# A change to a kernel

A Trainium2 kernel in Tile for eight cores. Each change is traced through the code before it is run; then its result is given, and at the end why.

## The reference

~~~python
import numpy as np
import jax
import jax.numpy as jnp
def _softmax(x, axis=-1):
    return jax.nn.softmax(x, axis=axis)
def _gelu(x):
    return jax.nn.gelu(x, approximate=True)
def _silu(x):
    return jax.nn.silu(x)
def _sigmoid(x):
    return jax.nn.sigmoid(x)
def _layernorm(x, axis=-1, eps=1e-5):
    m = jnp.mean(x, axis=axis, keepdims=True)
    v = jnp.var(x, axis=axis, keepdims=True)
    return (x - m) / jnp.sqrt(v + eps)
def _scatter_add(tgt, idx, src, axis=0):
    return tgt.at[idx].add(src)
def _segment_sum(src, seg, n):
    return jax.ops.segment_sum(src, seg, n)
kernel_name = 'mk_adj_preln_d2_adj_128_f04f2d'
def setup_float32(seed: int = 0):
    np.random.seed(seed)
    _w = jnp.asarray
    def _rec_inputs():
        import jax
        import jax.numpy as jnp
        _gk = jax.random.key(0)
        x = -0.000929 + 1 * jax.random.normal(jax.random.fold_in(_gk, 1), (8192, 128), jnp.float32)
        _w = (1.0 + jnp.arange(8192, dtype=jnp.float32)) ** -0.5
        _w = _w / _w.mean()
        _pij = jnp.clip(0.000976562 * _w[:, None] * _w[None, :], 0.0, 1.0)
        _a = jax.random.uniform(jax.random.fold_in(_gk, 2), (8192, 8192)) < _pij
        _a = jnp.logical_or(_a, jnp.eye(8192, dtype=bool))
        _af = _a.astype(jnp.float32)
        adj = _af
        return x, adj
    x, adj = _rec_inputs()
    def _L0_gnn_setup():
        import jax, jax.numpy as jnp
        import numpy as np
        N, DIN, DOUT = (8192, 128, 128)
        NEG = -9000000000000000.0
        ALPHA = 0.2
        key = jax.random.key(0)
        kx, ka, kw, ks, kr = jax.random.split(key, 5)
        X = jax.random.normal(kx, (N, DIN), dtype=jnp.float32)
        A = (jax.random.uniform(ka, (N, N)) < 0.01).astype(jnp.float32)
        A = A.at[jnp.arange(N), jnp.arange(N)].set(1.0)
        lim_w = float(np.sqrt(6.0 / (DIN + DOUT)))
        W = jax.random.uniform(kw, (DOUT, DIN), jnp.float32, -lim_w, lim_w)
        b = jnp.zeros((DOUT,), jnp.float32)
        lim_a = float(np.sqrt(6.0 / (DOUT + 1)))
        a_s = jax.random.uniform(ks, (DOUT, 1), jnp.float32, -lim_a, lim_a)
        a_r = jax.random.uniform(kr, (DOUT, 1), jnp.float32, -lim_a, lim_a)
        return {'X': X, 'A': A, 'W': W, 'b': b, 'a_s': a_s, 'a_r': a_r}
    _L0_gnn_all = _L0_gnn_setup()
    _L0_gnn_in = {k: v for k, v in _L0_gnn_all.items() if k in ('W', 'b', 'a_s', 'a_r', )}
    del _L0_gnn_all
    def _L1_gnn_setup():
        import jax, jax.numpy as jnp
        import numpy as np
        N = 8192
        F_IN = 128
        F_OUT = 128
        BLOCK = 64
        def _graph_pool(out, adj):
            neg = jnp.asarray(jnp.finfo(out.dtype).min, out.dtype)
            def body(_, adj_blk):
                masked = jnp.where(adj_blk[:, :, None] != 0, out[None, :, :], neg)
                return (None, jnp.max(masked, axis=1))
            _, blocks = jax.lax.scan(body, None, adj.reshape(N // BLOCK, BLOCK, N))
            return blocks.reshape(N, out.shape[-1])
        key = jax.random.key(0)
        k_in, k_adj, k_w, k_b = jax.random.split(key, 4)
        x = jax.random.normal(k_in, (N, F_IN), dtype=jnp.float32)
        adj = (jax.random.uniform(k_adj, (N, N)) < 0.01).astype(jnp.float32)
        adj = adj.at[jnp.arange(N), jnp.arange(N)].set(1.0)
        stdv = 1.0 / np.sqrt(F_OUT)
        weight = jax.random.uniform(k_w, (F_IN, F_OUT), minval=-stdv, maxval=stdv, dtype=jnp.float32)
        bias = jax.random.uniform(k_b, (F_OUT,), minval=-stdv, maxval=stdv, dtype=jnp.float32)
        return {'input': x, 'adj': adj, 'weight': weight, 'bias': bias}
    _L1_gnn_all = _L1_gnn_setup()
    _L1_gnn_in = {k: v for k, v in _L1_gnn_all.items() if k in ('weight', 'bias', )}
    del _L1_gnn_all
    return {
        "x": x,
        "adj": adj,
        "L0_gnn_W": _L0_gnn_in["W"],
        "L0_gnn_b": _L0_gnn_in["b"],
        "L0_gnn_a_s": _L0_gnn_in["a_s"],
        "L0_gnn_a_r": _L0_gnn_in["a_r"],
        "L1_gnn_weight": _L1_gnn_in["weight"],
        "L1_gnn_bias": _L1_gnn_in["bias"],
    }
def reference_float32(x, adj, L0_gnn_W, L0_gnn_b, L0_gnn_a_s, L0_gnn_a_r, L1_gnn_weight, L1_gnn_bias):
    import jax
    import jax.numpy as jnp
    def _L0_gnn_ref(X, A, W, b, a_s, a_r):
        import jax, jax.numpy as jnp
        import numpy as np
        N, DIN, DOUT = (8192, 128, 128)
        NEG = -9000000000000000.0
        ALPHA = 0.2
        H = X @ W.T + b
        s = H @ a_s
        r = H @ a_r
        e = jax.nn.leaky_relu(A * s + A * r.T, negative_slope=ALPHA)
        masked = jnp.where(A > 0, e, NEG)
        att = jax.nn.softmax(masked, axis=1)
        H_out = att @ H
        return H_out
    def _L1_gnn_ref(input, adj, weight, bias):
        import jax, jax.numpy as jnp
        import numpy as np
        N = 8192
        F_IN = 128
        F_OUT = 128
        BLOCK = 64
        def _graph_pool(out, adj):
            neg = jnp.asarray(jnp.finfo(out.dtype).min, out.dtype)
            def body(_, adj_blk):
                masked = jnp.where(adj_blk[:, :, None] != 0, out[None, :, :], neg)
                return (None, jnp.max(masked, axis=1))
            _, blocks = jax.lax.scan(body, None, adj.reshape(N // BLOCK, BLOCK, N))
            return blocks.reshape(N, out.shape[-1])
        h = input @ weight
        out = jnp.maximum(adj @ h + bias, 0.0)
        return _graph_pool(out, adj)
    h = jnp.maximum(_layernorm(x, axis=-1), 0.0)
    x = x + _L0_gnn_ref(h, adj, L0_gnn_W, L0_gnn_b, L0_gnn_a_s, L0_gnn_a_r)
    h = jnp.maximum(_layernorm(x, axis=-1), 0.0)
    x = x + _L1_gnn_ref(h, adj, L1_gnn_weight, L1_gnn_bias)
    return x
_drawn_inputs = setup_float32
def setup_float32(seed=0):
    import zlib
    import numpy as np
    out = dict(_drawn_inputs(seed))
    spreads = {'L0_gnn_b': (0.0, 0.1)}
    factors = {'L0_gnn_a_s': 36.547, 'L1_gnn_bias': 28.415}
    for name, (base, spread) in spreads.items():
        noise = np.random.default_rng([zlib.crc32(name.encode()), seed]).standard_normal(out[name].shape)
        drawn = base * np.exp(spread * noise) if base else spread * noise
        out[name] = jnp.asarray(drawn.astype(out[name].dtype))
    for name, factor in factors.items():
        out[name] = (out[name] * factor).astype(out[name].dtype)
    return out
def setup_inputs():
    return {k: jnp.asarray(v).astype(jnp.bfloat16) for k, v in setup_float32(0).items()}
def reference(**inputs):
    out = reference_float32(**{k: v.astype(jnp.float32) for k, v in inputs.items()})
    return jax.tree.map(lambda v: v.astype(jnp.bfloat16), out)
~~~

## The kernel

This version passes the check below. Parts that the changes do not touch are left out, as marked.

~~~python
from contextlib import ExitStack, nullcontext
import numpy as np
import concourse.bass as bass
from concourse import mybir
from concourse.kernels.custom_comms.mesh import tile_mesh_allgather_device
DT = mybir.dt
BF, F32, I32, U32 = DT.bfloat16, DT.float32, DT.int32, DT.uint32
ALU = mybir.AluOpType
AF = mybir.ActivationFunctionType
AX = mybir.AxisListType
PSUM = bass.MemoryType.PSUM
N, D, NC = 8192, 128, 8
HW = 132
GROUPS = [list(range(8))]
VT = [
# ... lines 16 to 32 left out
EARLY = (1, 2)
PIECES = {1: 0, 3: 2, 5: 4, 6: 6, 7: 7}
KP = 48
# ... lines 36 to 45 left out
def kernel(tc, ins, outs):
# ... lines 47 to 55 left out
    def gather_columns(dst, src):
        tile_mesh_allgather_device(tc, dst, src, "R (k a) t d -> S (a R) k t d", sizes={"k": 8, "a": 16},
                                   replica_groups=GROUPS)
    with ExitStack() as es:
        cst = es.enter_context(tc.tile_pool(name="cst", bufs=1))
        wk = es.enter_context(tc.tile_pool(name="wkX", bufs=1))
        psm = es.enter_context(tc.tile_pool(name="psm", bufs=1, space=PSUM))
        pab = es.enter_context(tc.tile_pool(name="pab", bufs=2, space=PSUM))
        pkw = es.enter_context(tc.tile_pool(name="pkw", bufs=2, space=PSUM))
        esb = es.enter_context(ExitStack())
        big = esb.enter_context(tc.tile_pool(name="big", bufs=1))
        at = [big.tile([128, 4, 64, 128], BF, name=f"at{h}") for h in range(2)]
        esA = esb.enter_context(ExitStack())
        pw = esA.enter_context(tc.tile_pool(name="wkA", bufs=1))
        W = pw.tile([128, D], BF, name="W")
        nc.sync.dma_start(W[:], ins["L0_gnn_W"][:, :])
        asr = pw.tile([128, 3], BF, name="asr")
        nc.sync.dma_start(asr[:, 0:1], ins["L0_gnn_a_s"][:, :])
        nc.sync.dma_start(asr[:, 1:2], ins["L0_gnn_a_r"][:, :])
        nc.sync.dma_start(asr[:, 2:3], ins["L0_gnn_b"][:].unsqueeze(1))
        xo = pw.tile([128, 8, D], BF, name="xo")
        nc.sync.dma_start(xo[:], x_c[bass.ds(pid, 1), :, :].rearrange("c (t p) d -> p (c t) d", p=128))
        W1 = cst.tile([128, D], BF, name="W1")
        nc.sync.dma_start(W1[:], ins["L1_gnn_weight"][:, :])
        bia = cst.tile([128, 1], BF, name="bia")
        nc.sync.dma_start(bia[:], ins["L1_gnn_bias"][:].unsqueeze(1))
        nat = at[1][:, 3, :, :].rearrange("p a b -> p (a b)")
        def transpose_rows(t):
            nc.sync.dma_start_transpose(
                at[t // 4][:, t % 4, :, :], adj_c[bass.ds(pid, 1), t * 128:(t + 1) * 128, :].rearrange("c a j -> (c a) j"))
        nc.sync.dma_start(nat, adj_c[bass.ds(pid, 1), 0:128, :].rearrange("c a j -> (c a) j"))
        for t in EARLY:
            transpose_rows(t)
        idf = pw.tile([128, 128], F32, name="idf")
        nc.vector.memset(idf[:], 1.0)
        nc.gpsimd.affine_select(idf[:], idf[:], pattern=[[-1, 128]], compare_op=ALU.is_equal, fill=0.0,
# ... lines 92 to 99 stand in the diff
        nc.vector.memset(half[:, 0:1], -0.5)
        nc.vector.memset(half[:, 1:2], 0.5)
        neg1 = cst.tile([128, 1], F32, name="neg1")
        nc.vector.memset(neg1[:], -1.0)
        pint = cst.tile([128, 1], I32, name="pint")
        nc.gpsimd.iota(pint[:], pattern=[[0, 1]], base=0, channel_multiplier=1)
        iri = pw.tile([128, 256], I32, name="iri", bufs=1)
# ... lines 107 to 112 stand in the diff
        nc.scalar.copy(Wx[:, 0:128], wtp[:])
        up = psm.tile([128, 2], F32, name="up", tag="sm")
        nc.tensor.matmul(up[:], lhsT=W[:], rhs=asr[:, 0:2], start=True, stop=True)
        us = cst.tile([128, 1], F32, name="us")
        nc.vector.tensor_copy(us[:], up[:, 0:1])
        ur = cst.tile([128, 1], F32, name="ur")
        nc.vector.tensor_copy(ur[:], up[:, 1:2])
        nc.vector.tensor_copy(Wx[:, 128:129], up[:, 1:2])
        bx = cst.tile([1, 129], BF, name="bx")
        bp = psm.tile([1, 128], F32, name="bp", tag="sm")
        nc.tensor.matmul(bp[:], lhsT=asr[:, 2:3], rhs=idb[:], start=True, stop=True)
        nc.vector.tensor_copy(bx[:, 0:128], bp[:])
        cr3 = cst.tile([128, 3], F32, name="cr3")
        asf = cst.tile([128, 3], F32, name="asf")
        nc.vector.tensor_copy(asf[:], asr[:])
        nc.vector.tensor_scalar(cr3[:, 0:2], asf[:, 0:2], asf[:, 2:3], None, ALU.mult)
# ... lines 129 to 135 left out
        nc.vector.tensor_scalar(c3[:, 3:4], c3[:, 2:3], 128.0 * 1.02, None, ALU.mult)
        nc.gpsimd.tensor_tensor(c3[:, 3:4], c3[:, 3:4], half[:, 1:2], ALU.pow)
        nR = cst.tile([128, 4], F32, name="nR")
        nc.vector.tensor_scalar(nR[:, 0:1], c3[:, 3:4], c3[:, 1:2], -1.0, ALU.add, ALU.mult)
        nc.vector.tensor_scalar(nR[:, 1:2], nR[:, 0:1], 0.2, None, ALU.mult)
        nc.vector.tensor_scalar(nR[:, 2:3], nR[:, 0:1], 0.8, None, ALU.mult)
# ... lines 142 to 150 left out
        for v, row in enumerate(VT):
            nc.gpsimd.memset(lim[:, 0, v:v + 1], 128.0 * row[6])
            nc.gpsimd.memset(lim[:, 1, v:v + 1], 128.0 * row[7])
        badi = cst.tile([128, 1], I32, name="badi")
        def layernorm(pool, src, dst, nt):
# ... lines 156 to 162 left out
            nc.vector.tensor_scalar(rs[:], mv[:, :, 1], 1e-5, None, ALU.add)
            nc.gpsimd.tensor_tensor(rs[:], rs[:], half[:, 0:1].to_broadcast([128, nt]), ALU.pow)
            for t in range(nt):
                nc.vector.tensor_scalar(dst[:, t, :], src[:, t, :], mv[:, t, 0:1], rs[:, t:t + 1],
                                        ALU.subtract, ALU.mult)
        x2 = cst.tile([128, 8, D], F32, name="x2")
        nc.scalar.copy(x2[:], xo[:])
        hs = pw.tile([128, 8, HW], BF, name="hs")
        nc.vector.memset(hs[:, :, 128:132], 0.0)
        qr = pw.tile([128, 8, 2], F32, name="qr")
        e_own = cst.tile([128, 8], BF, name="e_own")
        e_bc = cst.tile([128, 128], BF, name="e_bc")
        for g in range(0, 8, 4):
            ho = pw.tile([128, 4, D], F32, name="ho", tag="ho", bufs=2)
            layernorm(pw, xo[:, g:g + 4, :], ho, 4)
            hp_ = pab.tile([128, 4, 128], F32, name="hp_", tag="b")
            for t in range(4):
                nc.tensor.transpose(hp_[:, t, :], ho[:, t, :], idf[:])
            hoB = pw.tile([128, 4, 128], BF, name="hoB", tag="hoB", bufs=2)
            nc.scalar.activation(hoB[:], hp_[:], AF.Relu)
            hoT = pw.tile([128, 4, 128], F32, name="hoT", tag="hoT", bufs=2)
            nc.vector.tensor_scalar(hoT[:], hp_[:], 0.0, None, ALU.max)
            for i in range(0, 4, 2):
                hp = pab.tile([128, 2, 129], F32, name="hp", tag="a")
                for j in range(2):
                    nc.tensor.matmul(hp[:, j, :], lhsT=hoB[:, i + j, :], rhs=Wx[:], start=True, stop=False)
                    nc.tensor.matmul(hp[:, j, :], lhsT=onesb[0:1, :], rhs=bx[:], start=False, stop=True)
                t = g + i
                nc.scalar.activation(qr[:, t:t + 2, 0:1], hp[:, :, 128:129], AF.Exp, bias=nR[:, 1:2], scale=0.2)
                nc.scalar.activation(hs[:, t:t + 2, 129:130], hp[:, :, 128:129], AF.Exp, bias=nR[:, 2:3], scale=0.8)
                for j in range(2):
                    nc.vector.tensor_scalar(hs[:, t + j, 0:128], hp[:, j, 0:128], qr[:, t + j, 0:1], None, ALU.mult)
                nc.vector.tensor_copy(hs[:, t:t + 2, 128:129], qr[:, t:t + 2, 0:1])
            if g == 0:
                sp = psm.tile([128, 128], F32, name="sp", tag="sm")
                nc.tensor.matmul(sp[:], lhsT=us[:].to_broadcast([128, 128]), rhs=hoT[:, 0, :], start=True, stop=True)
                zz = pw.tile([128, 128], F32, name="zz", tag="zz")
                nc.vector.tensor_scalar(zz[:], sp[:], nR[:, 3:4], 60.0, ALU.add, ALU.min)
                nc.scalar.activation(e_bc[:], zz[:], AF.Exp, scale=0.8)
            spo = psm.tile([128, 4], F32, name="spo", tag="sm")
            for t in range(4):
                nc.tensor.matmul(spo[:, t:t + 1], lhsT=hoT[:, t, :], rhs=us[:], start=True, stop=True)
# ... lines 205 to 284 stand in the diff
        rho = wl.tile([128, 8, 8], F32, name="rho")
        nc.scalar.copy(rho[:], Hs[:, :, :, 129])
        h2o = wl.tile([128, 8, D], BF, name="h2o", tag="ho")
        wb = wk.tile([128, 1024], BF, name="wb")
        def add_pos(ps, us, S):
            k, n = 16 // S, len(range(64)[us])
            nc.tensor.matmul(ps, lhsT=onesb[0:1, :], rhs=phi[:, us, :].to_broadcast([1, n, k]), start=True, stop=False)
            nc.tensor.matmul(ps, lhsT=onesb[0:1, :], rhs=plo[:, :, ::S].to_broadcast([1, n, k]), start=False, stop=False)
        def pack(t, h, pos):
            kw = pkw.tile([128, 512], F32, name="kw", tag="kw")
            if pos:
                add_pos(kw[:], slice(h, 64, 2), 1)
            for u in range(32):
                nc.tensor.matmul(kw[:, u * 16:u * 16 + 16], lhsT=at[t // 4][:, t % 4, 2 * u + h, :], rhs=pk[:],
                                 start=not pos, stop=(not pos) or u == 31)
            return kw
# ... lines 301 to 308 left out
        def slots(v, kws):
            t, r0, n, S, Wk, K, lo, hi = VT[v]
            F = 1024 // S
            Wn = Wk or F
            ki = wk.tile([128, Wn, 1], I32, name="ki", tag="ki", bufs=2)
            if Wk:
                ws = wk.tile([128, Wk], F32, name="ws", tag="ws", bufs=2)
                n = Wk // len(kws)
                for h, kw in enumerate(kws):
                    wrk = wk.tile([128, F // len(kws)], F32, name="mr", tag="mrw", bufs=2)
                    top8s(kw(), F // len(kws), n, ws[:, h * n:(h + 1) * n], wrk[:])
# ... lines 320 to 323 left out
            bits = wk.tile([128, Wn, 8], I32, name="bits", tag="bits", bufs=1)
            nc.vector.tensor_tensor(bits[:], ki[:].to_broadcast([128, Wn, 8]), maskc[:].to_broadcast([128, Wn, 8]),
                                    ALU.bitwise_and)
            kp = wk.tile([128, Wn, 1], I32, name="kp", tag="kp", bufs=2)
            nc.vector.tensor_scalar(kp[:], ki[:], 8191, None, ALU.bitwise_and)
            kf = wk.tile([128, Wn, 1], F32, name="kf", tag="kf", bufs=2)
            if S == 1:
                nc.vector.tensor_copy(kf[:], kp[:])
            else:
                nc.vector.tensor_scalar(kf[:], kp[:], hub[v][1][:, 0:1], None, ALU.add)
            tv = wk.tile([128, Wn, 8], F32, name="tv", tag="tv", bufs=1)
            nc.vector.tensor_tensor(tv[:], kf[:].to_broadcast([128, Wn, 8]), tb[:].to_broadcast([128, Wn, 8]), ALU.add)
            kk = wk.tile([128, Wn, 8], F32, name="kk", tag="kk", bufs=2)
            nc.vector.scalar_tensor_tensor(kk[:], bits[:], 1.0, tv[:], ALU.min, ALU.mult)
            vs = wk.tile([128, K], F32, name="vs", tag="vs", bufs=2)
            top8s(kk[:].rearrange("p w b -> p (w b)"), Wn * 8, K, vs[:], None)
            nc.vector.tensor_copy(ovf[:, 5 * v + 2:5 * v + 3], vs[:, K - 1:K])
            return vs
        hub = {}
# ... lines 343 to 359 stand in the diff
            nb = hi - lo
            cnt = wk.tile([128, 1], F32, name="cnt", tag="cnt", bufs=2)
            valid = wk.tile([128, K], F32, name="valid", tag="valid", bufs=2)
            nc.vector.tensor_scalar(valid[:], vs[:], 0.0, 0.0, ALU.is_gt, ALU.add, accum_out=cnt[:])
            cb = wk.tile([128, 1], BF, name="cb", tag="cb", bufs=2)
# ... lines 365 to 372 stand in the diff
            else:
                nc.vector.tensor_scalar(off, op[:], offs[:, v - 1, 3:4], None, ALU.add)
            ti = wk.tile([128, 3, K], I32, name="ti", tag="ti", bufs=2)
            nc.vector.tensor_scalar(ti[:, 0, :], vs[:], -1.0, 0.0, ALU.add, ALU.max)
            nc.vector.tensor_scalar(ti[:, 1, :], ti[:, 0, :], 31, None, ALU.bitwise_and)
            nc.vector.tensor_scalar(ti[:, 2, :], ti[:, 0, :], 5, None, ALU.logical_shift_right)
            Vc = wk.tile([128, 4, K], BF, name="Vc", tag="Vc", bufs=2)
            nc.vector.tensor_copy(Vc[:, 0, :], ti[:, 2, :])
            fl = wk.tile([128, K], F32, name="fl", tag="fl", bufs=2)
            f2 = wk.tile([128, K], F32, name="f2", tag="f2", bufs=2)
            if S == 1:
                nc.vector.tensor_tensor(fl[:], ti[:, 1, :], firstc[:, 0:K], ALU.add)
                nc.vector.tensor_scalar(f2[:], iof1[:, 0:K], cnt[:], None, ALU.is_equal)
            else:
                d = wk.tile([128, 2], F32, name="d", tag="d", bufs=2)
                nc.vector.tensor_scalar(d[:], off[:, 1:3], off[:, 0:1], None, ALU.subtract)
                nc.vector.tensor_scalar(fl[:], iof[:, 0:K], d[:, 0:1], 32.0, ALU.is_equal, ALU.mult)
                nc.vector.tensor_add(fl[:], fl[:], ti[:, 1, :])
                nc.vector.tensor_scalar(f2[:], iof1[:, 0:K], d[:, 1:2], None, ALU.is_equal)
            nc.vector.scalar_tensor_tensor(Vc[:, 1, :], f2[:], 64.0, fl[:], ALU.mult, ALU.add)
            nc.vector.tensor_copy(Vc[:, 2, :], (prow if S == 1 else hub[v][2])[:].to_broadcast([128, K]))
# ... lines 394 to 397 left out
            pi = wk.tile([128, 2, K], I32, name="pi", tag="pi", bufs=2)
            nc.vector.tensor_scalar(pi[:, 0, :], iof[:, 0:K], off[:, 0:1], None, ALU.add)
            nc.vector.tensor_scalar(pi[:, 1, :], pi[:, 0, :], 7, None, ALU.logical_shift_right)
            bk = wk.tile([128, K, 1], BF, name="bk", tag="bk", bufs=2)
            nc.vector.scalar_tensor_tensor(bk[:, :, 0], pi[:, 1, :], float(1 - lo), valid[:], ALU.add, ALU.mult)
            om = wk.tile([128, 1], I32, name="om", tag="om", bufs=2)
            nc.vector.tensor_scalar(om[:], pi[:, 0, 0:1], 127, None, ALU.bitwise_and)
            omf = wk.tile([128, 1], F32, name="omf", tag="omf", bufs=2)
            nc.vector.tensor_copy(omf[:], om[:])
            Z = wk.tile([128, KP + 128], BF, name="Z", tag="Z", bufs=2)
            nc.vector.tensor_scalar(Z[:], zi[:], omf[:], None, ALU.is_equal)
            bo = wk.tile([128, 1, nb, K], BF, name="bo", tag="bo")
            nc.vector.tensor_tensor(bo[:, 0], bk[:].rearrange("p k o -> p o k").to_broadcast([128, nb, K]),
                                    iob1[:, :, 0:nb].rearrange("p o b -> p b o").to_broadcast([128, nb, K]), ALU.is_equal)
            rh = wk.tile([128, nv, nb, K], BF, name="rh", tag="rh")
            spread = nc.vector.tensor_tensor(rh[:], bo[:].to_broadcast([128, nv, nb, K]),
                                    Vc[:, 0:nv, :].unsqueeze(2).to_broadcast([128, nv, nb, K]), ALU.mult)
            if first:
                nc.tensor.matmul(E[:], lhsT=zb[:, 0:128], rhs=zb[:, 0:nv * NB[t]], start=True, stop=False)
            with behind(QUEUE.get((t, "edges"))):
                for k in range(K):
                    placed = nc.tensor.matmul(E[:, :, lo:hi], lhsT=Z[:, KP - k:KP - k + 128], rhs=rh[:, :, :, k],
# ... lines 420 to 434 left out
        def unpack(g):
            a = co[g[0]]
            n = sum(NB[t] for t in g)
            lo = wk.tile([128, 3, n], I32, name="lo", tag="lo", bufs=1)
            nc.vector.tensor_copy(lo[:, 0, :], EE[:, 1, a:a + n])
            nc.vector.tensor_scalar(lo[:, 1, :], lo[:, 0, :], 31, None, ALU.bitwise_and)
            nc.vector.scalar_tensor_tensor(idxa[:, a:a + n], EE[:, 0, a:a + n], 32.0, lo[:, 1, :], ALU.mult, ALU.add)
            nc.vector.tensor_scalar(lo[:, 2, :], lo[:, 0, :], 32, None, ALU.bitwise_and)
            nc.vector.tensor_scalar(nsta[:, a:a + n], lo[:, 2, :], 0.0, None, ALU.is_equal)
            nc.vector.tensor_scalar(lsta[:, a:a + n], lo[:, 0, :], 64.0, None, ALU.is_ge)
        acc = {}
        packed = {}
# ... lines 447 to 450 left out
        def extract(v, between=None):
            t, r0, n, S, Wk, K, lo, hi = VT[v]
            F = 1024 // S
            if S == 1:
                kws = packed.pop(t) if t in packed else [lambda h=h: pack(t, h, True)[:] for h in range(2)]
            else:
                if v == 0:
                    for h in range(2):
                        nc.scalar.copy(wb[:].rearrange("p (u h l) -> p h u l", h=2, l=16)[:, h],
                                       pack(0, h, False)[:].rearrange("p (u l) -> p u l", l=16))
                make_hub(v)
                def hubwords():
                    kw = pkw.tile([128, 512], F32, name="kwh", tag="kw")
                    add_pos(kw[:, 0:F], slice(0, 64), S)
                    wv = wb[:].rearrange("p (w s) -> p s w", s=S)
                    for s in range(S):
                        nc.tensor.matmul(kw[:, 0:F], lhsT=hub[v][0][:, S - s:S - s + 128], rhs=wv[:, s, :],
                                         start=False, stop=s == S - 1)
                    return kw[:, 0:F]
# ... lines 470 to 475 left out
            if S == 1 and t < 7:
                with behind(QUEUE.get((t + 1, "words"))):
                    ahead = [pack(t + 1, h, True)[:] for h in range(2)]
                packed[t + 1] = [lambda kw=kw: kw for kw in ahead]
# ... lines 480 to 488 left out
        def layer1(part, h2s, halves):
            for m, t in enumerate(PARTS[part]):
                for k in range(8):
                    for i in halves:
                        nc.tensor.matmul(o1p[i][:], lhsT=h2s[:, k, m, :], rhs=at[i][:, :, 8 * t + k, :],
                                         start=t == 0 and k == 0, stop=t == 7 and k == 7)
        def layer0_dense():
            num = pab.tile([128, 129], F32, name="num", tag="b")
            for j0 in range(0, 64, 4):
# ... lines 498 to 502 left out
                nc.gpsimd.tensor_tensor(wt[:], T[:], at[0][:, 0, j0:j0 + 4, :], ALU.mult)
                for jt in range(j0, j0 + 4):
                    Hj = Hs[:, jt % 8, jt // 8, 0:129]
                    nc.tensor.matmul(num[:], lhsT=at[0][:, 0, jt, :], rhs=Hj, start=jt == 0, stop=False)
# ... lines 507 to 510 left out
        def residual(t, num):
# ... lines 512 to 514 left out
            nc.scalar.copy(sums[part][:, t - part[0], :], num[:])
        def layer0_sparse(t):
            nb = NB[t]
            num = pab.tile([128, 129], F32, name="nums", tag="a")
            for b0 in range(0, nb, 4):
                g = min(4, nb - b0)
                G = wl.tile([128, 4, HW], BF, name="G", tag="G", bufs=6)
                for b in range(b0, b0 + g):
                    Gb = G[:, b - b0, :]
                    oh = wl.tile([128, 128], BF, name="oh", tag="oh", bufs=14)
                    nc.vector.tensor_scalar(oh[:], iorow[:], rid[t][:, b:b + 1], None, ALU.is_equal)
                    nc.gpsimd.indirect_dma_start(
                        out=Gb, out_offset=None, in_=htab[:, :],
                        in_offset=bass.IndirectOffsetOnAxis(ap=idx[t][:, b:b + 1], axis=0))
# ... lines 529 to 536 left out
        def finish0(part, h2s):
# ... lines 538 to 540 left out
            for t in range(n):
                nc.vector.scalar_tensor_tensor(x2[:, a + t, :], sums[PARTS[part]][:, t, 0:128], rd[:, t, :], x2[:, a + t, :],
                                               ALU.mult, ALU.add)
            hb = wl.tile([128, n, D], BF, name="hb", tag="o1o")
            layernorm(wl, x2[:, a:a + n, :], hb, n)
            for c in range(0, n, 4):
                g = min(4, n - c)
                hop = pab.tile([128, 4, 128], BF, name="hop2", tag="a")
                for t in range(g):
                    nc.tensor.transpose(hop[:, t, :], hb[:, c + t, :], idb[:])
                hT = wl.tile([128, 4, 128], BF, name="hT", tag="hT")
                nc.scalar.activation(hT[:, 0:g, :], hop[:, 0:g, :], AF.Relu)
                h2p = pab.tile([128, 4, 128], F32, name="h2p", tag="a")
                for t in range(g):
                    nc.tensor.matmul(h2p[:, t, :], lhsT=hT[:, t, :], rhs=W1[:], start=True, stop=True)
                nc.scalar.copy(h2o[:, a + c:a + c + g, :], h2p[:, 0:g, :])
            gather_columns(h2s, h2o[:, a:a + n, :])
        def general(ws):
            idg = ws.tile([128, 128], F32, name="idg")
            nc.vector.tensor_copy(idg[:], idb[:])
# ... lines 561 to 567 left out
            for t in range(8):
                ho = ws.tile([128, 1, D], F32, name="ho", tag="ho")
                layernorm(ws, xs[:, t:t + 1, :], ho, 1)
                hop = pab.tile([128, 128], F32, name="hop", tag="a")
# ... lines 572 to 576 left out
                hp = pab.tile([128, 128], F32, name="hp", tag="a")
                nc.tensor.matmul(hp[:], lhsT=hoB[:], rhs=Wx[:, 0:128], start=True, stop=False)
                nc.tensor.matmul(hp[:], lhsT=onesb[0:1, :], rhs=bx[:, 0:128], start=False, stop=True)
                nc.scalar.copy(hg[:, t, 0:128], hp[:])
                sp = pab.tile([128, 128], F32, name="sp", tag="b")
                nc.tensor.matmul(sp[:], lhsT=us[:].to_broadcast([128, 128]), rhs=hoT[:], start=True, stop=True)
                nc.vector.tensor_scalar(s_bc[:, t, :], sp[:], c3[:, 0:1], None, ALU.add)
                so = pab.tile([128, 2], F32, name="so", tag="b")
                nc.tensor.matmul(so[:, 0:1], lhsT=hoT[:], rhs=us[:], start=True, stop=True)
                nc.tensor.matmul(so[:, 1:2], lhsT=hoT[:], rhs=ur[:], start=True, stop=True)
                nc.vector.tensor_scalar(s_own[:, t:t + 1], so[:, 0:1], c3[:, 0:1], None, ALU.add)
                r1 = ws.tile([128, 1], F32, name="r1", tag="r1")
                nc.vector.tensor_scalar(r1[:], so[:, 1:2], c3[:, 1:2], None, ALU.add)
# ... lines 590 to 594 left out
            nc.vector.tensor_tensor(ra[:], Hg[:, :, :, 128], Hg[:, :, :, 129], ALU.add)
            nc.vector.memset(Hg[:, :, :, 128:129], 1.0)
            csp = psm.tile([128, 129], F32, name="csp", tag="sm")
            for jt in range(64):
                nc.tensor.matmul(csp[:], lhsT=onesb[:], rhs=Hg[:, jt % 8, jt // 8, 0:129], start=jt == 0, stop=jt == 63)
# ... lines 600 to 603 left out
            for t in range(8):
                mx = ws.tile([128, 128], F32, name="mx", tag="mx")
                nc.vector.memset(mx[:], -3e30)
                def masked(jt):
                    a = ws.tile([128, 128], F32, name="a", tag="a", bufs=2)
                    nc.vector.tensor_scalar(a[:], at[t // 4][:, t % 4, jt, :], -1.0, 1e30, ALU.add, ALU.mult)
                    return a
                for jt in range(64):
                    a = masked(jt)
                    nc.vector.scalar_tensor_tensor(mx[:], a[:], ra[:, jt % 8, jt // 8:jt // 8 + 1], mx[:], ALU.add, ALU.max)
                mT = pab.tile([128, 128], F32, name="mT", tag="a")
                nc.tensor.transpose(mT[:], mx[:], idg[:])
                mr = ws.tile([128, 3], F32, name="mr_", tag="mr_")
                nc.vector.reduce_max(mr[:, 0:1], mT[:], axis=AX.X)
                nc.vector.tensor_scalar(em[:, t:t + 1], mr[:, 0:1], -1e29, None, ALU.is_lt)
                nc.vector.tensor_scalar(mr[:, 0:1], mr[:, 0:1], s_own[:, t:t + 1], None, ALU.add)
                nc.vector.tensor_scalar(mr[:, 1:2], mr[:, 0:1], 0.2, None, ALU.mult)
# ... lines 621 to 623 left out
                mbp = pab.tile([128, 128], F32, name="mbp", tag="a")
                nc.tensor.transpose(mbp[:], mb[:], idg[:])
                nc.vector.tensor_copy(mb[:], mbp[:])
                num = pab.tile([128, 129], F32, name="numg", tag="b")
                for jt in range(64):
                    a = masked(jt)
                    z = ws.tile([128, 128], F32, name="z", tag="z", bufs=2)
                    nc.vector.tensor_scalar(z[:], s_bc[:, t, :], ra[:, jt % 8, jt // 8:jt // 8 + 1], None, ALU.add)
                    nc.vector.scalar_tensor_tensor(z[:], z[:], 0.2, z[:], ALU.mult, ALU.max)
                    nc.vector.tensor_sub(z[:], z[:], mb[:])
                    nc.vector.tensor_tensor(z[:], z[:], a[:], ALU.add)
# ... lines 635 to 637 left out
                    nc.vector.tensor_tensor(p[:], z[:], at[t // 4][:, t % 4, jt, :], ALU.mult)
                    nc.tensor.matmul(num[:], lhsT=p[:], rhs=Hg[:, jt % 8, jt // 8, 0:129], start=jt == 0, stop=jt == 63)
                nm = ws.tile([128, 129], F32, name="nm", tag="nm")
                nc.vector.scalar_tensor_tensor(nm[:], cs[:], em[:, t:t + 1], num[:], ALU.mult, ALU.add)
                nc.vector.reciprocal(nm[:, 128:129], nm[:, 128:129])
                nc.vector.scalar_tensor_tensor(x2[:, t, :], nm[:, 0:128], nm[:, 128:129], x2[:, t, :], ALU.mult, ALU.add)
                ho = ws.tile([128, 1, D], F32, name="ho", tag="ho")
                layernorm(ws, x2[:, t:t + 1, :], ho, 1)
                hop = pab.tile([128, 128], F32, name="hop", tag="a")
# ... lines 647 to 649 left out
                hp = pab.tile([128, 128], F32, name="hp", tag="a")
                nc.tensor.matmul(hp[:], lhsT=hoB[:], rhs=W1[:], start=True, stop=True)
                nc.scalar.copy(hd[:, t, :], hp[:])
            h2 = big.tile([128, 8, 8, D], BF, name="h2g", tag="hs")
            gather_columns(h2[:], hd[:])
            og = [pab.tile([128, 4, 128], F32, name=f"og{i}", tag="b") for i in range(2)]
            for jt in range(64):
                for i in range(2):
                    nc.tensor.matmul(og[i][:], lhsT=h2[:, jt % 8, jt // 8, :], rhs=at[i][:, :, jt, :],
                                     start=jt == 0, stop=jt == 63)
            for i in range(2):
                oT = ws.tile([128, 4, 128], BF, name="oT", tag="oT")
                nc.scalar.activation(oT[:], og[i][:], AF.Relu, bias=bia_f[:])
                for t in range(4):
                    tp = pab.tile([128, 128], BF, name="tpg", tag="a")
                    nc.tensor.transpose(tp[:], oT[:, t, :], idb[:])
                    nc.vector.tensor_copy(hd[:, 4 * i + t, :], tp[:])
# ... lines 667 to 669 left out
            for t in range(8):
                cols = ws.tile([128, 128], BF, name="cols", tag="cols")
                with tc.For_i(0, 128) as i:
                    m2 = ws.tile([128, 4, D], BF, name="m2", tag="m2")
                    for q in range(4):
                        mk = ws.tile([128, 16, 1], BF, name="mk", tag="mk")
                        nc.vector.tensor_copy(mk[:], at[t // 4][:, t % 4, 16 * q:16 * q + 16, bass.ds(i, 1)])
                        pr = ws.tile([128, 2, 8, D], BF, name="pr", tag="pr")
                        nc.vector.tensor_tensor(pr[:], o1[:, :, 2 * q:2 * q + 2, :].rearrange("p k t d -> p t k d"),
                                                mk[:].rearrange("p (t k) o -> p t k o", k=8).to_broadcast([128, 2, 8, D]), ALU.mult)
                        nc.vector.tensor_reduce(m2[:, q, :], pr[:].rearrange("p t k d -> p d t k"), axis=AX.XY, op=ALU.max)
                    nc.vector.tensor_tensor(m2[:, 0:2, :], m2[:, 0:2, :], m2[:, 2:4, :], ALU.max)
                    nc.vector.tensor_tensor(m2[:, 0, :], m2[:, 0, :], m2[:, 1, :], ALU.max)
                    tp = pab.tile([128, 128], BF, name="tpg", tag="a")
                    nc.tensor.transpose(tp[:], m2[:, 0, :], idb[:])
                    nc.vector.reduce_max(cols[:, bass.ds(i, 1)], tp[:], axis=AX.X)
                tp = pab.tile([128, 128], BF, name="tpg", tag="a")
                nc.tensor.transpose(tp[:], cols[:], idb[:])
                mo = ws.tile([128, 128], F32, name="mo", tag="mo")
                nc.vector.tensor_scalar(em[:, t:t + 1], em[:, t:t + 1], float(np.finfo(np.float32).min), None, ALU.mult)
                nc.vector.tensor_scalar(mo[:], tp[:], em[:, t:t + 1], None, ALU.add)
                nc.vector.tensor_add(fg[:, t, :], mo[:], x2[:, t, :])
            eg = big.tile([128, 8, 8, D], BF, name="eg", tag="hs")
            tile_mesh_allgather_device(tc, eg[:], fg[:], "R p t d -> S p R t d", replica_groups=GROUPS)
            for t in range(8):
# ... lines 695 to 700 stand in the diff
        o1p = [pab.tile([128, 4, 128], F32, name=f"o1p{i}", tag="b") for i in range(2)]
        for _ in dense:
            pass
        steps = {"sparse": layer0_sparse, "finish": lambda part: finish0(part, h2s[part])}
        for t in range(1, 8):
            def between():
                for step, n in SLOTS[t]:
                    steps[step](n)
            extract(t + 4, between if t in SLOTS else None)
        layer0_sparse(7)
        finish0(len(PARTS) - 1, h2s[-1])
        for part in range(len(PARTS) - 1):
            layer1(part, h2s[part], (0, 1))
        o1T = wl.tile([128, 8, 128], BF, name="o1T", tag="ho")
        o1o = wl.tile([128, 8, 128], BF, name="o1o", tag="o1o")
        for i in range(2):
            layer1(len(PARTS) - 1, h2s[-1], (i,))
            nc.scalar.activation(o1T[:, 4 * i:4 * i + 4, :], o1p[i][:], AF.Relu, bias=bia_f[:])
            tpo = pab.tile([128, 4, 128], BF, name="tpo", tag="a")
            for t in range(4):
                nc.tensor.transpose(tpo[:, t, :], o1T[:, 4 * i + t, :], idb[:])
# ... lines 722 to 727 left out
        fc = wk.tile([128, 6, 5 * len(VT) + 1], F32, name="fc", tag="kk", bufs=2)
        nc.vector.tensor_tensor(fc[:, 0, :], ovf[:], thr[:], ALU.is_gt)
        nc.vector.reduce_sum(bad[:, 0:1], fc[:, 0, :], axis=AX.X)
        nv_ = len(VT)
        nc.vector.tensor_tensor(fc[:, 1, 0:nv_], offs[:, :, 2], offs[:, :, 1], ALU.is_le)
        nc.vector.tensor_tensor(fc[:, 2, 0:nv_], offs[:, :, 3], lim[:, 1, :], ALU.is_gt)
        nc.vector.tensor_tensor(fc[:, 3, 0:nv_], offs[:, :, 0], lim[:, 0, :], ALU.is_lt)
        nc.vector.reduce_sum(bad[:, 1:4], fc[:, 1:4, 0:nv_], axis=AX.X)
# ... lines 736 to 738 left out
        nc.tensor.matmul(badp[:], lhsT=onesb[:], rhs=badb[:], start=True, stop=True)
        esC = esb.enter_context(ExitStack())
        wc = esC.enter_context(tc.tile_pool(name="wkC", bufs=2))
        finf = wc.tile([128, 8 * D + 2], BF, name="finf", bufs=1)
        fin = finf[:, 2:].rearrange("p (t d) -> p t d", d=D)
        nc.vector.reduce_max(bad[:, 4:5], badp[:], axis=AX.X)
# ... lines 745 to 747 left out
        for n_, t in enumerate(order):
            nb = NB[t]
            pool = pab.tile([128, 128], F32, name="pool", tag="b")
            prev = None
            for b0 in range(0, nb, 4):
# ... lines 753 to 755 left out
                gT = pab.tile([128, 4, 128], BF, name="gT", tag="a")
                ns = psm.tile([128, 4, 128], F32, name="ns", tag="sm")
                for b in range(g):
                    nc.tensor.matmul(ns[:, b, :], lhsT=nst[t][:, b0 + b:b0 + b + 1].to_broadcast([128, 128]), rhs=idb[:],
                                     start=True, stop=True)
                nss = wc.tile([128, 4, 128], BF, name="nss", tag="nss", bufs=2)
                nc.scalar.copy(nss[:, 0:g, :], ns[:, 0:g, :])
                for b in range(g):
                    nc.gpsimd.indirect_dma_start(
                        out=G[:, b, :], out_offset=None, in_=o1tab[:, :],
                        in_offset=bass.IndirectOffsetOnAxis(ap=idx[t][:, b0 + b:b0 + b + 1], axis=0))
                    nc.tensor.transpose(gT[:, b, :], G[:, b, :], idb[:])
                sc = wc.tile([128, 4, 128], BF, name="scn", tag="scn")
                nc.vector.tensor_tensor_scan(
                    sc[:, 0:g, :].rearrange("p b e -> p (b e)"), nss[:, 0:g, :].rearrange("p b e -> p (b e)"),
                    gT[:, 0:g, :].rearrange("p b e -> p (b e)"), 0.0 if prev is None else prev, ALU.mult, ALU.max)
                prev = sc[:, g - 1, 127:128]
                if blk % 2:
                    bT = psm.tile([128, 4, 128], BF, name="bT", tag="E")
                else:
                    bT = pkw.tile([128, 4, 128], BF, name="bT", tag="kw")
                sb = wc.tile([128, 4, 128], BF, name="sb", tag="sb")
                for b in range(g):
                    nc.tensor.transpose(bT[:, b, :], sc[:, b, :], idb[:])
                for b in range(g):
                    nc.scalar.activation(sb[:, b, :], bT[:, b, :], AF.Copy, scale=lst[t][:, b0 + b:b0 + b + 1])
                for b in range(g):
                    oe = wc.tile([128, 128], BF, name="oe", tag="oe", bufs=6)
                    nc.vector.tensor_scalar(oe[:], iorow[:], rid[t][:, b0 + b:b0 + b + 1], None, ALU.is_equal)
                    nc.tensor.matmul(pool[:], lhsT=oe[:], rhs=sb[:, b, :], start=b0 + b == 0, stop=b0 + b == nb - 1)
            nc.vector.tensor_add(fin[:, n_, :], x2[:, t, :], pool[:])
            if n_ in PIECES:
# ... lines 788 to 790 left out
                tile_mesh_allgather_device(tc, evf[:], finf[:, a * D + 2 - f0:(n_ + 1) * D + 2], "R p f -> S p R f",
# ... lines 792 to 797 left out
                if a == 0:
                    nc.vector.tensor_reduce(bad[:, 5:6], evf[:, :, 0], axis=AX.X, op=ALU.max)
                    nc.vector.tensor_scalar(badi[:], bad[:, 5:6], 0.5, None, ALU.is_gt)
        esC.close()
        flag = nc.values_load(badi[0:1, 0:1], min_val=0, max_val=1)
        with tc.If(flag > 0):
            with tc.tile_pool(name="wkS", bufs=1) as ws:
                general(ws)
~~~

## The check

Each version is built for the chip and then run in the instruction-level simulator with its race detector on. The run must end, and the outputs must be finite and agree with the reference within bounds. A version can fail by a data race, a semaphore race, a deadlock, NaN or inf, wrong values, a read of memory that it has not written, or a refusal by the build. The simulator fills memory that was never written with NaN and refuses most reads of bytes that still belong to an earlier tile. Tile gives a tile its slot at its first write; tiles of one tag take their slots in the order in which the code first writes them, while other ready work may be reordered; a deadlock over slots is found when the kernel is built.

## Change 1, to the kernel above

~~~diff
--- before.py
+++ after.py
@@ -92,8 +92,9 @@
                                 base=0, channel_multiplier=1)
         idb = cst.tile([128, 128], BF, name="idb")
         nc.vector.tensor_copy(idb[:], idf[:])
-        onesb = cst.tile([128, 128], BF, name="onesb")
-        nc.vector.memset(onesb[:], 1.0)
+        ones2 = cst.tile([128, 144], BF, name="ones2")
+        nc.vector.memset(ones2[:], 1.0)
+        onesb = ones2[:, 0:128]
         onesf = pw.tile([128, 128], F32, name="onesf")
         nc.vector.memset(onesf[:], 1.0)
         half = cst.tile([128, 2], F32, name="half")
@@ -107,6 +108,58 @@
         nc.gpsimd.iota(iri[:], pattern=[[1, 256]], base=0, channel_multiplier=0)
         ziw = pw.tile([128, KP + 128], I32, name="ziw", bufs=1)
         nc.gpsimd.iota(ziw[:], pattern=[[1, KP + 128]], base=128 - KP, channel_multiplier=0)
+        iorow = cst.tile([128, 128], BF, name="iorow")
+        nc.vector.tensor_copy(iorow[:], iri[:, 0:128])
+        iof = cst.tile([128, KP], F32, name="iof")
+        nc.vector.tensor_copy(iof[:], iri[:, 0:KP])
+        iof1 = cst.tile([128, KP], F32, name="iof1")
+        nc.vector.tensor_scalar(iof1[:], iof[:], 1.0, None, ALU.add)
+        firstc = cst.tile([128, KP], I32, name="firstc")
+        nc.vector.tensor_scalar(firstc[:], iof[:], 0.0, 32.0, ALU.is_equal, ALU.mult)
+        prow = cst.tile([128, 1], BF, name="prow")
+        nc.vector.tensor_copy(prow[:], pint[:])
+        iob1 = cst.tile([128, 1, 32], BF, name="iob1")
+        nc.vector.tensor_scalar(iob1[:, 0, :], iri[:, 0:32], 1.0, None, ALU.add)
+        zi = cst.tile([128, KP + 128], BF, name="zi")
+        nc.vector.tensor_scalar(ziw[:], ziw[:], 127, None, ALU.bitwise_and)
+        nc.vector.tensor_copy(zi[:], ziw[:])
+        pm = pw.tile([128, 2], I32, name="pm", bufs=1)
+        nc.vector.tensor_scalar(pm[:, 0:1], pint[:], 7, None, ALU.bitwise_and)
+        nc.vector.tensor_scalar(pm[:, 1:2], pint[:], 3, None, ALU.logical_shift_right)
+        pmf = pw.tile([128, 2], F32, name="pmf", bufs=1)
+        nc.vector.tensor_copy(pmf[:], pm[:])
+        e8 = pw.tile([128, 8], F32, name="e8", bufs=1)
+        nc.vector.tensor_copy(e8[:], iri[:, 0:8])
+        tb = cst.tile([128, 1, 8], F32, name="tb")
+        nc.vector.tensor_scalar(tb[:, 0, :], e8[:], 64.0, 1.0, ALU.mult, ALU.add)
+        p2 = pw.tile([128, 8], F32, name="p2", bufs=1)
+        for b in range(8):
+            nc.gpsimd.memset(p2[:, b:b + 1], float(1 << (13 + b)))
+        maskc = cst.tile([128, 1, 8], I32, name="maskc")
+        nc.vector.tensor_copy(maskc[:, 0, :], p2[:])
+        sel8 = pw.tile([128, 8], F32, name="sel8", bufs=1)
+        val = pw.tile([128, 1], F32, name="val", bufs=1)
+        nc.vector.tensor_scalar(sel8[:], e8[:], pmf[:, 0:1], None, ALU.is_equal)
+        nc.vector.tensor_mul(sel8[:], sel8[:], p2[:])
+        nc.vector.reduce_sum(val[:], sel8[:], axis=AX.X)
+        pk = cst.tile([128, 16], BF, name="pk")
+        nc.vector.tensor_scalar(pk[:], iri[:, 0:16], pmf[:, 1:2], val[:], ALU.is_equal, ALU.mult)
+        plo = cst.tile([1, 1, 16], BF, name="plo")
+        nc.vector.tensor_scalar(plo[:, 0, :], iri[0:1, 0:16], 512.0, None, ALU.mult)
+        wi = pw.tile([1, 2, 64], I32, name="wi")
+        nc.vector.tensor_scalar(wi[:, 0, :], iri[0:1, 0:64], 3, None, ALU.logical_shift_right)
+        nc.vector.tensor_scalar(wi[:, 1, :], iri[0:1, 0:64], 7, None, ALU.bitwise_and)
+        phi = cst.tile([1, 64, 1], BF, name="phi")
+        nc.vector.scalar_tensor_tensor(phi[:, :, 0], wi[:, 1, :], 8.0, wi[:, 0, :], ALU.mult, ALU.add)
+        zb = cst.tile([128, 128], BF, name="zb")
+        nc.vector.memset(zb[:], 0.0)
+        tri = {}
+        for S in (1, 2, 4, 8, 16):
+            for nm, base in (("lt", 0), ("le", S)):
+                m = cst.tile([128, 128 // S, S], BF, name=f"tri{nm}{S}")
+                nc.gpsimd.affine_select(m[:], ones2[:, 0:128].rearrange("p (a b) -> p a b", b=S), pattern=[[S, 128 // S], [0, S]],
+                                        compare_op=ALU.is_gt, fill=0.0, base=base, channel_multiplier=-1)
+                tri[nm, S] = m[:].rearrange("p a b -> p (a b)")
         wtp = psm.tile([128, 128], BF, name="wtp", tag="sm")
         nc.tensor.transpose(wtp[:], W[:], idb[:])
         Wx = cst.tile([128, 129], BF, name="Wx")
@@ -205,80 +258,10 @@
             zo = pw.tile([128, 4], F32, name="zo", tag="zo")
             nc.vector.tensor_scalar(zo[:], spo[:], nR[:, 3:4], 60.0, ALU.add, ALU.min)
             nc.scalar.activation(e_own[:, g:g + 4], zo[:], AF.Exp, scale=0.8)
-        iorow = cst.tile([128, 128], BF, name="iorow")
-        nc.vector.tensor_copy(iorow[:], iri[:, 0:128])
-        iof = cst.tile([128, KP], F32, name="iof")
-        nc.vector.tensor_copy(iof[:], iri[:, 0:KP])
-        iof1 = cst.tile([128, KP], F32, name="iof1")
-        nc.vector.tensor_scalar(iof1[:], iof[:], 1.0, None, ALU.add)
-        firstc = cst.tile([128, KP], I32, name="firstc")
-        nc.vector.tensor_scalar(firstc[:], iof[:], 0.0, 32.0, ALU.is_equal, ALU.mult)
-        prow = cst.tile([128, 1], BF, name="prow")
-        nc.vector.tensor_copy(prow[:], pint[:])
-        iob1 = cst.tile([128, 1, 32], BF, name="iob1")
-        nc.vector.tensor_scalar(iob1[:, 0, :], iri[:, 0:32], 1.0, None, ALU.add)
-        zi = cst.tile([128, KP + 128], BF, name="zi")
-        nc.vector.tensor_scalar(ziw[:], ziw[:], 127, None, ALU.bitwise_and)
-        nc.vector.tensor_copy(zi[:], ziw[:])
-        pm = pw.tile([128, 2], I32, name="pm", bufs=1)
-        nc.vector.tensor_scalar(pm[:, 0:1], pint[:], 7, None, ALU.bitwise_and)
-        nc.vector.tensor_scalar(pm[:, 1:2], pint[:], 3, None, ALU.logical_shift_right)
-        pmf = pw.tile([128, 2], F32, name="pmf", bufs=1)
-        nc.vector.tensor_copy(pmf[:], pm[:])
-        e8 = pw.tile([128, 8], F32, name="e8", bufs=1)
-        nc.vector.tensor_copy(e8[:], iri[:, 0:8])
-        tb = cst.tile([128, 1, 8], F32, name="tb")
-        nc.vector.tensor_scalar(tb[:, 0, :], e8[:], 64.0, 1.0, ALU.mult, ALU.add)
-        p2 = pw.tile([128, 8], F32, name="p2", bufs=1)
-        for b in range(8):
-            nc.gpsimd.memset(p2[:, b:b + 1], float(1 << (13 + b)))
-        maskc = cst.tile([128, 1, 8], I32, name="maskc")
-        nc.vector.tensor_copy(maskc[:, 0, :], p2[:])
-        sel8 = pw.tile([128, 8], F32, name="sel8", bufs=1)
-        val = pw.tile([128, 1], F32, name="val", bufs=1)
-        nc.vector.tensor_scalar(sel8[:], e8[:], pmf[:, 0:1], None, ALU.is_equal)
-        nc.vector.tensor_mul(sel8[:], sel8[:], p2[:])
-        nc.vector.reduce_sum(val[:], sel8[:], axis=AX.X)
-        pk = cst.tile([128, 16], BF, name="pk")
-        nc.vector.tensor_scalar(pk[:], iri[:, 0:16], pmf[:, 1:2], val[:], ALU.is_equal, ALU.mult)
-        plo = cst.tile([1, 1, 16], BF, name="plo")
-        nc.vector.tensor_scalar(plo[:, 0, :], iri[0:1, 0:16], 512.0, None, ALU.mult)
-        wi = pw.tile([1, 2, 64], I32, name="wi")
-        nc.vector.tensor_scalar(wi[:, 0, :], iri[0:1, 0:64], 3, None, ALU.logical_shift_right)
-        nc.vector.tensor_scalar(wi[:, 1, :], iri[0:1, 0:64], 7, None, ALU.bitwise_and)
-        phi = cst.tile([1, 64, 1], BF, name="phi")
-        nc.vector.scalar_tensor_tensor(phi[:, :, 0], wi[:, 1, :], 8.0, wi[:, 0, :], ALU.mult, ALU.add)
-        ioq = cst.tile([128, 144], BF, name="ioq")
-        nc.vector.tensor_copy(ioq[:], iri[:, 0:144])
-        zb = cst.tile([128, 128], BF, name="zb")
-        nc.vector.memset(zb[:], 0.0)
-        tri = {}
-        for S in (1, 2, 4, 8, 16):
-            sh = S.bit_length() - 1
-            us_ = pw.tile([128, 1], I32, name="us_", tag="us_")
-            nc.vector.tensor_scalar(us_[:], pint[:], sh, None, ALU.logical_shift_right)
-            uf = pw.tile([128, 1], F32, name="uf", tag="uf")
-            nc.vector.tensor_copy(uf[:], us_[:])
-            vsi = pw.tile([128, 128], I32, name="vsi", tag="vsi")
-            nc.vector.tensor_scalar(vsi[:], iri[:, 0:128], sh, None, ALU.logical_shift_right)
-            vf = pw.tile([128, 128], BF, name="vf", tag="vf")
-            nc.vector.tensor_copy(vf[:], vsi[:])
-            for nm, op in (("lt", ALU.is_gt), ("le", ALU.is_ge)):
-                m = cst.tile([128, 128], BF, name=f"tri{nm}{S}")
-                nc.vector.tensor_scalar(m[:], vf[:], uf[:], None, op)
-                tri[nm, S] = m
         Hs = big.tile([128, 8, 8, HW], BF, name="Hs", tag="hs")
         gather_columns(Hs[:], hs[:])
         transpose_rows(3)
         nc.sync.dma_start(columns(htab), Hs[:])
-        for q in range(8):
-            tp = pab.tile([128, 8, 128], BF, name="tp", tag="b")
-            for j in range(8):
-                nc.tensor.transpose(tp[:, j, :], nat[:, (q * 8 + j) * 128:(q * 8 + j + 1) * 128], idb[:])
-            nc.scalar.copy(at[0][:, 0, q * 8:q * 8 + 8, :], tp[:])
-        for t in range(1, 8):
-            if t not in EARLY and t != 3:
-                transpose_rows(t)
         esA.close()
         esA = esb.enter_context(ExitStack())
         wl = esA.enter_context(tc.tile_pool(name="wkL", bufs=1))
@@ -343,17 +326,17 @@
         offs = cst.tile([128, len(VT), 4], F32, name="offs")
         def make_hub(v):
             t, r0, n, S, Wk, K, lo, hi = VT[v]
-            ci = wk.tile([128, 3], I32, name="ci", tag="ci", bufs=2)
+            ci = wk.tile([128, 2], I32, name="ci", tag="ci", bufs=2)
             nc.vector.tensor_scalar(ci[:, 0:1], pint[:], S - 1, None, ALU.bitwise_and)
             nc.vector.tensor_scalar(ci[:, 1:2], pint[:], S.bit_length() - 1, None, ALU.logical_shift_right)
-            nc.vector.tensor_scalar(ci[:, 2:3], pint[:], 1 - r0, S, ALU.add, ALU.mult)
-            sc = wk.tile([128, 3], F32, name="sc", tag="sc", bufs=2)
+            sc = wk.tile([128, 2], F32, name="sc", tag="sc", bufs=2)
             nc.vector.tensor_copy(sc[:], ci[:])
             nc.vector.tensor_scalar(sc[:, 0:1], sc[:, 0:1], 512.0, None, ALU.mult)
             rb = wk.tile([128, 1], BF, name="rb", tag="rb", bufs=2)
             nc.vector.tensor_scalar(rb[:], sc[:, 1:2], float(r0), None, ALU.add)
             m = wk.tile([128, 144], BF, name="mat", tag="mat", bufs=2)
-            nc.vector.tensor_scalar(m[:], ioq[:], sc[:, 2:3], None, ALU.is_equal)
+            nc.gpsimd.affine_select(m[:], ones2[:], pattern=[[1, 144]], compare_op=ALU.is_equal, fill=0.0,
+                                    base=-(1 - r0) * S, channel_multiplier=-S)
             hub[v] = (m, sc, rb)
         def compact(v, vs, E, first, last):
             t, r0, n, S, Wk, K, lo, hi = VT[v]
@@ -365,8 +348,8 @@
             nc.vector.tensor_copy(cb[:], cnt[:])
             op = psm.tile([128, 4], F32, name="op", tag="sm")
             with behind(QUEUE.get((t, "counts"))):
-                for j, w_ in enumerate((tri["lt", 1], tri["lt", S], tri["le", S], onesb)):
-                    nc.tensor.matmul(op[:, j:j + 1], lhsT=w_[:], rhs=cb[:], start=True, stop=True)
+                for j, w_ in enumerate((tri["lt", 1], tri["lt", S], tri["le", S], onesb[:])):
+                    nc.tensor.matmul(op[:, j:j + 1], lhsT=w_, rhs=cb[:], start=True, stop=True)
             off = offs[:, v, :]
             if first:
                 nc.vector.tensor_copy(off, op[:])
@@ -695,6 +678,15 @@
                 nc.sync.dma_start(out[t * 1024:(t + 1) * 1024, :].rearrange("(p c) d -> p c d", c=8), eg[:, :, t, :])
         bia_f = cst.tile([128, 1], F32, name="bia_f")
         nc.scalar.copy(bia_f[:], bia[:])
+        packed[1] = [lambda kw=pack(1, h, True)[:]: kw for h in range(2)]
+        for q in range(8):
+            tp = pab.tile([128, 8, 128], BF, name="tp", tag="b")
+            for j in range(8):
+                nc.tensor.transpose(tp[:, j, :], nat[:, (q * 8 + j) * 128:(q * 8 + j + 1) * 128], idb[:])
+            nc.scalar.copy(at[0][:, 0, q * 8:q * 8 + 8, :], tp[:])
+        for t in range(1, 8):
+            if t not in EARLY and t != 3:
+                transpose_rows(t)
         dense = layer0_dense()
         hflat = big.tile([128, 64 * D], BF, name="h2s", tag="hs")
         h2s = [hflat[:, 8 * p[0] * D:8 * (p[-1] + 1) * D].rearrange("p (k t d) -> p k t d", k=8, d=D) for p in PARTS]
~~~

### Trace

**Step 1: hunks in order.**
1. `onesb` [128,128] becomes a view of the new `ones2` [128,144] in `cst`, memset to 1.0.
2. The constants `iorow` to `zb` move up before `wtp`. `ioq` is gone. `tri` is built by `affine_select` from `ones2` instead of shifts and compares, and its entries become access patterns rather than tiles.
3. The old block goes, and with it the `nat` transposes into `at[0][:, 0]` (PSUM tag "b") and `transpose_rows` for 4 to 7.
4. `make_hub`: `ci` and `sc` shrink to two columns, and `m` comes from `affine_select`.
5. `compact`: `w_` is used without `[:]`, with `onesb[:]` in the tuple.
6. Before `dense`: `packed[1]` is filled by two `pack` calls (PSUM tag "kw"), then come the `nat` transposes, then rows 4 to 7.

**Step 2: is the `ones2` view wide enough and written?** The memset covers all 144 columns. Uses such as `onesb[0:1, :]` and `onesb[:]` slice a [128,128] view. `make_hub` reads `ones2[:]`, 144 wide, into `m` of 144. Widths match, and `nc.vector.memset(ones2[:], 1.0)` closes it.

**Step 3: does `tri` keep its values?** The old "lt" was (c>>sh) > (p>>sh). The new value is S*a - p > 0, with a = c//S. For S=4, p=5: old a > 1; new 4a > 5, so a >= 2. For S=16, p=127: old a > 7, never; new 16a > 127 needs a=8, never. For S=1 it is c > p in both. The old "le" was a >= p>>sh. The new one is S*a + S - p > 0: for S=4, p=5, 4a > 1, so a >= 1, equal to 5>>2. Both kept.

The output and `ones2` operands lie in SBUF, so GpSimd touches no PSUM. `m` has shape [128, 128//S, S] and the view of `ones2` matches it.

**Step 4: does the hub matrix keep its values?** Before: j == (p + 1 - r0)*S. Now: j - (1-r0)*S - S*p == 0, the same equation. With r0=0, S=16, p=7, j=128, within 144; for p=8, j=144 lies outside in both versions. Column 2 of `sc` served only the removed compare in the printed lines; `slots` reads `hub[v][1][:, 0:1]`. Column 0 is still scaled by 512 and column 1 still feeds `rb`.

**Step 5: are the moved constants written before use?** `iri`, `ziw` and `pint` are all filled by `iota` above the new place. `pw` tiles such as `pm` and `wi` are still allocated before `esA.close()`. In `compact`, three `tri` entries are rearranged access patterns and `onesb[:]` is one too, so dropping `[:]` is legal.

**Step 6: do the moved transposes stay ordered?** `nat` lives in `at[1][:, 3]`, which is t=7's destination. Its reads are still written before `transpose_rows(7)`, so that overwrite follows them as a tracked write-after-read. `pack(1, ...)` reads `at[0][:, 1]`, written by the early `transpose_rows(1)`. Readers of `at[0][:, 0]` are `pack(0, ...)` and the dense layer. The calls of `extract` for v=0 to 4 lie in lines left out. The only printed loop calls `extract(t + 4)` for t from 1, hence v=5 to 11. If they were called above the moved block, they would read `at[0][:, 0]` before its writes; the printed lines do not decide that.

**Step 7: who holds the two "kw" slots?** `pkw` has `bufs=2`, and `pack` takes one slot per call under `tag="kw"`. In order:
- `packed[1]`, h=0: kw #0, slot 0, 512 fp32 = 2 KiB, one bank.
- `packed[1]`, h=1: kw #1, slot 1.
- hub v=0, `pack(0, 0, False)`: kw #2, needing the release of #0.
- `pack(0, 1, False)`: kw #3, needing the release of #1.
- `kwh` for v=0 and on: #4 and later.

Previously `extract(5)` found `t in packed` false and made lambdas that pack only when `slots` calls `kw()`, so the pair existed only around its own use. Now the pair is held from before the hub until `packed.pop(t)`.

**Step 8: can the pair be read early enough to free the slots?** Its readers are the `top8s(kw(), ...)` calls in `slots(5)`. DVE work may be reordered, so the question is whether `top8s` for tile 1 can go ahead of the hub. It writes `ws` (tag "ws", bufs 2) and `mr` (tag "mrw", bufs 2). Tiles of one tag are first written in code order, so it can go ahead only if no hub variant writes these tags, that is, only if every hub has `Wk` of zero. If instead `slots(5)` had no `Wk`, its reader would fill `ki`, which every hub fills first, and the circle would be immediate.

**Step 9: does a hub use `Wk`?** `VT` is left out, so code and space must say. `make_hub` serves tile 0 and `tri` covers S up to 16. A variant holds 128/S rows: S = 16, 8, 4, 2 give 8+16+32+64 = 120 rows, and one more variant covers the remaining 8, which makes five, agreeing with v=0 to 4.

For S=2, F = 512. Without `Wk`, Wn = 512: `bits` takes 16 KiB, `tv` 16 KiB and `kk` 2 x 16 KiB, 64 KiB in all. The two `at` tiles take 128 KiB and `Hs` takes 8*8*132*2 = 16.5 KiB, so the sum is already 208.5 KiB against about 208 KiB usable on the Trainium skill's SBUF page, before `cst`, `wl` and the rest. So an S=2 hub must have `Wk`. The sizing `F // len(kws)` also fits a hub with a single word tile and `Wk` set.

**Step 10: close the circle.** `top8s` for v=5 may first write its `ws` only after the hub's `ws` (v=3 on this layout). That hub `ws` needs `kwh`, a "kw" tile after #2 and #3. It also needs `wb`, copied from #2 and #3. Those need the release of #0 and #1, which waits for `top8s` of v=5. No schedule breaks this: PE waits for a slot, and DVE waits for tag order. A third slot does not exist. The other pools use tags "sm" and "E" (2 banks) and "a" and "b" with two each (4 banks), so with "kw" all eight banks are taken.

**Step 11: anything else at the end?** The loop in `packed[1]` binds each `kw` as a default argument, so both halves stay distinct. `phi`, `plo` and `pk` exist by then. The moved `tp` tiles use tag "b" before `num`, and each is freed by its scalar copy.

**Step 12: weighing.** The masks, hub matrix and moved constants keep their values. The eager `packed[1]` holds both "kw" slots across the hub extraction, which needs that tag itself, and its reader is tied behind the hub by the tag order of `ws` and `mrw`. The forecast is a slot deadlock found when the kernel is built. The remaining doubt is the unseen `VT` and the unseen hub calls: with no hub `Wk` the version could pass, and with hub calls above the moved block it would read unwritten `at[0][:, 0]`.

Verdict before the run: it deadlocks (chance of passing: 14 in 100).

### Result

The version passed the check.

## Why change 1 passed

A near version produced NaN or inf:

~~~text
concourse.bass_interp.WorkerFailure: Worker process crashed during simulation: 1 (exit code 1), 4 (exit code 1), 5 (exit code 1), 6 (exit code 1), 7 (exit code 1)
Worker 1 raised bass_rust.NonfiniteError: rd_1789 has 1 nonfinite elements, 0.78125%
(The other workers' errors are in this exception's `raised`, and on stderr.)
~~~

From that version to this one:

~~~diff
--- before.py
+++ after.py
@@ -263,7 +263,4 @@
         transpose_rows(3)
         nc.sync.dma_start(columns(htab), Hs[:])
-        for t in range(1, 8):
-            if t not in EARLY and t != 3:
-                transpose_rows(t)
         esA.close()
         esA = esb.enter_context(ExitStack())
@@ -688,4 +685,7 @@
                 nc.tensor.transpose(tp[:, j, :], nat[:, (q * 8 + j) * 128:(q * 8 + j + 1) * 128], idb[:])
             nc.scalar.copy(at[0][:, 0, q * 8:q * 8 + 8, :], tp[:])
+        for t in range(1, 8):
+            if t not in EARLY and t != 3:
+                transpose_rows(t)
         dense = layer0_dense()
         hflat = big.tile([128, 64 * D], BF, name="h2s", tag="hs")
~~~

The place that could most easily break is `nat`. It is a view of `at[1][:, 3]`, the tile that `transpose_rows(7)` fills, and tile 0's rows wait there until PE transposes them into `at[0][:, 0]`.

Dependencies follow the order in which the code issues accesses. An early `transpose_rows(7)` therefore raises no race: the later reads of `nat` simply see tile 7's data. In the near version rows 4 to 7 were issued before `esA.close()`, ahead of the moved `nat` transposes. Tile 0's adjacency was then built from tile 7's bytes, so a row could lose its self-loop and all its neighbours. The message reports one nonfinite element of 128 (0.78125%) in an `rd` tile. A reciprocal of an empty row sum is the likely source, since the lines that write `rd` are not printed.

This version issues the rows after the `nat` loop, so the DMA into `at[1][:, 3]` waits for the reads. This rule comes from the code's order and Tile's tracking.

The early "kw" pair is harmless: the build found no slot deadlock, so `packed[1]` can be consumed and its two slots freed. The printed calls reach `extract(5)` first, but the calls for the hubs are left out, so the order is inferred. The masks and the hub matrix keep their values, as steps 3 and 4 computed.

On a chip. No chip run of this version is shown, and a pass in the simulator leaves that open.

The trace in hindsight. The pass shows that the circle of steps 7 to 10 does not close, and its weakest link is step 7, which took an unprinted order as given. It numbered the hub's `pack(0, 0, False)` as kw #2, straight after `packed[1]`, and assumed that tile 0's hubs are extracted before tile 1. No printed line says so. The printed top level goes from `packed[1] = ...` through the `nat` loop, `for _ in dense` and into `extract(t + 4, ...)`, whose first trip takes v=5.

Tile 0's layer 0 is `layer0_dense`, and its printed lines read `at[0][:, 0, ...]` and `Hs` with no edge list. The printed use of `idx[t]` over `order` is in the final pool loop. So the hubs have no printed need to come first, and the likely order is pair, `extract(5)`, hubs later.

Steps 8 and 10 build on that order. Step 9 also fitted a fifth variant to "the remaining 8" rows, and its argument that an S=2 hub needs `Wk` cannot close a circle whose order is unproven.

Step 6 did close the `nat` overwrite correctly, but step 12 did not name it as the riskiest access. Step 6 also listed too few readers of `at[0][:, 0]`: `layer1` reads `at[i][:, :, 8 * t + k, :]` and `general` reads `at[t // 4][:, t % 4, jt, :]`, both of them called after the moved block.

To carry over. When a tile parks data in another tile's destination, check that the overwriting DMA is issued after the last read of the parked data. Before claiming a slot deadlock from an early allocation, establish from the calls which user of the tag comes next.
